# A change to a kernel

A Trainium2 kernel in raw Bass. Each change is traced through the code before it is run; then its result is given, and at the end why.

## The inputs

From the reference program:

~~~python
kernel_name = 'mk_conv_seq_d2_conv_nchw512_r4_034d18'
~~~

The reference program's inputs, by name, type and shape:

~~~text
x: float32 [32, 128, 32, 32]
L0_conv_W_theta: float32 [64, 128]
L0_conv_b_theta: float32 [64]
L0_conv_W_phi: float32 [64, 128]
L0_conv_b_phi: float32 [64]
L0_conv_W_fuse: float32 [128, 128]
L0_conv_b_fuse: float32 [128]
L1_conv_gn_w: float32 [128]
L1_conv_gn_b: float32 [128]
L1_conv_q_w: float32 [128, 128]
L1_conv_q_b: float32 [128]
L1_conv_k_w: float32 [128, 128]
L1_conv_k_b: float32 [128]
L1_conv_v_w: float32 [128, 128]
L1_conv_v_b: float32 [128]
L1_conv_p_w: float32 [128, 128]
L1_conv_p_b: float32 [128]
~~~

## The kernel

This version passes the check below. Parts that the changes do not touch are left out, as marked.

~~~python
from contextlib import ExitStack
import concourse.bass as bass
from concourse import mybir
F32 = mybir.dt.float32
F32R = mybir.dt.float32r
ALU = mybir.AluOpType
ACT = mybir.ActivationFunctionType
AX = mybir.AxisListType
C = 128
D = 64
P = 128
HALF = 512
EPS = 1e-5
GROUPS = 32
SLOTS = 16
PHASE = 8
GROUP = 4
T_LAG = 3
PV_LAG = 7
OUT_LAG = 11
UNITS = {0: "gn1", 1: "gn2", 2: "v2", 3: "v3", 4: "k0", 5: "k1", 6: "q0", 7: "w0", 8: "q1",
         9: "tp0", 10: "w1", 11: "tp1", 12: "w2", 13: "w3", 14: "v0", 15: "v1"}
STAGES = 4
STAGE = {name: n % STAGES for n, name in enumerate(UNITS[s] for s in range(SLOTS) if UNITS[s][0] in "vw")}
H_SLOT = 2
H_LO_SLOTS = (3, 4)
X_SLOT = 7
X_LO_SLOTS = (8, 10)
INS = ["x", "w_theta_t", "w_phi_t", "w_fuse_t", "q_w_t", "k_w_t", "p_w_t", "v_w", "vectors", "ident", "group_avg"]
B_TP, B_FUSE, B_Q, B_K, B_V, B_P, GN_W, GN_B = range(8)
def attention_pair(nc: bass.Bass, x, w_theta_t, w_phi_t, w_fuse_t, q_w_t, k_w_t, p_w_t, v_w, vectors,
                   ident_in, group_avg_in, y):
    NB, _, N = x.shape
    KB = N // P
# ... lines 35 to 59 left out
    def x_at(g):
        i, s = divmod(g, SLOTS)
        return int(s == X_SLOT and -1 <= i <= NB - 2)
    def out0_at(g):
        return int(group_at(g - OUT_LAG + 3) and (g - OUT_LAG) % SLOTS < PHASE)
    def out1_at(g):
        return int(group_at(g - OUT_LAG + 3) and (g - OUT_LAG) % SLOTS >= PHASE)
    def before(what, i, s):
        if isinstance(i, int):
            return sum(what(g) for g in range(-SLOTS, SLOTS * i + s))
        at2, at3 = before(what, 2, s), before(what, 3, s)
        per = at3 - at2
        off = at2 - 2 * per
        return i * per + off if off >= 0 else i * per - (-off)
    def here(what, i, s):
        return bool(what(SLOTS * (i if isinstance(i, int) else 2) + s))
    def or_none(value):
        return max(value, 0) if isinstance(value, int) else value
    def iterations(eng, body, first):
        for i in range(first, 2):
            body(i)
        with eng.Fori(2, NB - 1) as i:
            body(i)
        for i in (NB - 1, NB, NB + 1):
            body(i)
    with ExitStack() as ctx:
        def sb(name, shape, dt=F32):
            return ctx.enter_context(nc.sbuf_tensor(name, shape, dt))
        def ps(name, shape):
            return ctx.enter_context(nc.psum_tensor(name, shape, F32))
        def sem(name):
            return ctx.enter_context(nc.semaphore(name))
        ident = sb("ident_sb", [P, P])
        group_avg = sb("group_avg_sb", [P, P])
        vec = sb("vec", [C, 8])
        vec_ready = sb("vec_ready", [C, 3])
        neg_half = sb("neg_half", [C, 1])
        w_tp = sb("w_tp", [C, C])
        w_f = sb("w_f", [C, C])
        w_q = sb("w_q", [C, C])
        w_k = sb("w_k", [C, C])
        p_t = sb("p_t", [C, C])
        v_n = sb("v_n", [C, C])
        w_pv = sb("w_pv", [C, C])
        w_hl = {n: sb(f"w_{n}_hl", [C, 2, C], F32R) for n in ("tp", "f", "q", "k", "pv")}
        xs = sb("xs", [C, N])
        xr = sb("xr", [C, N])
        x1 = sb("x1", [C, N])
        x1_res = sb("x1_res", [C, N])
        y_sb = sb("y_sb", [C, N])
        x_hi, x_lo = sb("x_hi", [C, N], F32R), sb("x_lo", [C, N], F32R)
        h = sb("h", [C, N])
        h_hi, h_lo = sb("h_hi", [C, N], F32R), sb("h_lo", [C, N], F32R)
        stage = sb("stage", [P, STAGES, 2, 2, C])
        theta2 = sb("theta2", [C, N], F32R)
        phi2 = sb("phi2", [C, 2, N], F32R)
        q_hi, q_lo = sb("q_hi", [C, N], F32R), sb("q_lo", [C, N], F32R)
        k_hi, k_lo = sb("k_hi", [C, N], F32R), sb("k_lo", [C, N], F32R)
        v_hi = [sb(f"v_hi{n}", [P, KB, C], F32R) for n in range(2)]
        v_lo = [sb(f"v_lo{n}", [P, KB, C], F32R) for n in range(2)]
        e = sb("e", [P, 4, N])
        et_hi = [sb(f"et_hi{n}", [P, KB, HALF], F32R) for n in range(2)]
        et_lo = [sb(f"et_lo{n}", [P, KB, HALF], F32R) for n in range(2)]
        neg_max, den, rden = sb("neg_max", [P, 4]), sb("den", [P, 4]), sb("rden", [P, 4])
        stats, mean_var, gmv = sb("stats", [C, 2, 6]), sb("mean_var", [C, 2]), sb("gmv", [C, 2])
        dev, dev2, gvar, gvar_eps, rstd = (sb(n, [C, 1]) for n in ("dev", "dev2", "gvar", "gvar_eps", "rstd"))
        gn_a, gn_t, gn_b = (sb(n, [C, 1]) for n in ("gn_a", "gn_t", "gn_b"))
        s_ps = ps("s_ps", [P, 2, N])
        t_ps = [ps(f"t_ps{n}", [P, HALF]) for n in range(2)]
        o_ps = ps("o_ps", [C, HALF])
        m_ps = ps("m_ps", [C, HALF])
        def first_units(i):
            return isinstance(i, int) and i == -1
# ... lines 133 to 135 left out
        s_wload = sem("other_weights_loaded")
        s_const = sem("constants_set")
        s_scaled = sem("weights_scaled")
        s_wpv = sem("w_pv_product")
        s_wpv_sb = sem("w_pv_copied")
        s_whi = sem("weights_hi")
        s_weights = sem("weights_split")
        s_xs = sem("xs_loaded")
        s_xr = sem("xr_loaded")
        s_copy = [sem(f"x1_res_copied{n}") for n in range(2)]
        s_store = [sem(f"y_stored{n}") for n in range(2)]
        s_scores = sem("scores_ready")
        s_max = sem("neg_max_ready")
        s_exp = sem("exp_ready")
        s_rden = sem("rden_ready")
        s_prob = sem("prob_ready")
        s_tr = sem("transposed")
        s_thi = sem("et_hi_ready")
        s_tlo = sem("et_lo_ready")
        s_pv = sem("value_product_ready")
        s_out = sem("output_taken")
        s_unit = sem("unit_ready")
        s_evac = sem("unit_taken_by_act")
        s_theta = sem("theta_hi_ready")
        s_direct = sem("unit_hi_lo_ready")
        s_phi = sem("phi_twice")
# ... lines 162 to 165 left out
        s_xsplit = sem("x_split")
        s_stats = sem("bn_stats_ready")
        s_mv = sem("mean_var_ready")
        s_dev, s_dev2 = sem("dev_ready"), sem("dev2_ready")
# ... lines 170 to 174 left out
        s_h = sem("h_split")
        block = ctx.enter_context(nc.Block())
        LOADS0 = ((w_tp[:, 0:D], w_theta_t), (w_tp[:, D:C], w_phi_t), (vec[:, :], vectors), (w_f[:, :], w_fuse_t))
        LOADS = ((ident[:, :], ident_in), (p_t[:, :], p_w_t), (v_n[:, :], v_w), (w_q[:, :], q_w_t),
                 (w_k[:, :], k_w_t), (group_avg[:, :], group_avg_in))
        SPLITS = (("tp", w_tp), ("f", w_f), ("q", w_q), ("k", w_k), ("pv", w_pv))
        @block.sync
        def _(sp):
            sp.dma_start(xs[:, :], x[0]).then_inc(s_xs, 16)
# ... lines 184 to 186 left out
                sp.dma_start(dst, src).then_inc(s_wload, 16)
            def batch(t, b):
                return t[b] if isinstance(b, int) else t[bass.ds(b, 1)].rearrange("a c n -> c (a n)")
            def body(i):
                if here(x_at, i, X_SLOT) and not first_units(i):
                    sp.wait_ge(s_xsplit, 2 * before(x_at, i, 0))
                    sp.dma_start(xs[:, :], batch(x, i + 1)).then_inc(s_xs, 16)
                if here(out0_at, i, OUT_LAG):
                    sp.wait_ge(s_out, before(group_at, i, -PHASE))
                    sp.dma_start(xr[:, :], batch(x, i)).then_inc(s_xr, 16)
                for half, s in ((0, OUT_LAG - PHASE), (1, OUT_LAG - PHASE + GROUP)):
                    cols = slice(half * HALF, (half + 1) * HALF)
                    sp.wait_ge(s_out, before(group_at, i, s + 1 - OUT_LAG + 3))
                    if here(out1_at, i, s):
                        sp.dma_start(batch(y, i - 2)[:, cols], y_sb[:, cols]).then_inc(s_store[half], 16)
                    if here(h_at, i, H_SLOT):
                        sp.dma_start(x1_res[:, cols], x1[:, cols]).then_inc(s_copy[half], 16)
                for s in (s for s, name in UNITS.items() if name[0] == "t" and here(tp_at, i, s)):
                    half = int(UNITS[s][-1])
                    cols = slice(half * HALF, (half + 1) * HALF)
                    sp.wait_ge(s_direct, before(direct_at, i, s) + 1)
                    sp.dma_start(phi2[0:D, :, cols].bitcast(F32), phi2[D:C, :, cols].bitcast(F32)).then_inc(s_phi, 16)
            iterations(sp, body, first=-1)
            for half in range(2):
                sp.wait_ge(s_store[half], 16 * NB)
        @block.tensor
        def _(pe):
            pe.wait_ge(s_weights, 2)
            def product(out, terms, start=True, stop=True):
                for n, (lhs_t, rhs) in enumerate(terms):
                    mm = pe.matmul(out, lhs_t, rhs, start=start and n == 0, stop=stop and n == len(terms) - 1)
                return mm
# ... lines 219 to 252 left out
            def values(i, s):
# ... lines 254 to 264 left out
                    pe.wait_ge(s_out, before(group_at, i, first))
                g = first // GROUP % 2
                for kb in (2 * quarter, 2 * quarter + 1):
                    mm = product(o_ps[:, :], [(v_hi[layer][:, kb, :], et_hi[g][:, kb, :]),
                                              (v_lo[layer][:, kb, :], et_hi[g][:, kb, :]),
                                              (v_hi[layer][:, kb, :], et_lo[g][:, kb, :])],
                                 start=kb == 0, stop=kb == KB - 1)
                if quarter == 3:
                    mm.then_inc(s_pv, 1)
            def unit(i, s):
                if not here(unit_at, i, s):
                    return
                name = UNITS[s]
                out = bank(i, s)
                if first_units(i):
                    pe.wait_ge(s_evac, or_none(before(unit_at, i, s) - 1))
                    pe.wait_ge(s_direct, or_none(before(unit_at, i, s) - 1))
                else:
                    pe.wait_ge(s_evac, before(unit_at, i, s))
                    pe.wait_ge(s_direct, before(direct_at, i, s))
                if name == "gn1":
                    pe.wait_ge(s_mv, before(gn1_at, i, s) + 1)
                    mm = pe.matmul(out[:, 0:2], group_avg[:, :], mean_var[:, :], start=True, stop=True)
                elif name == "gn2":
# ... lines 289 to 311 left out
            def body(i):
                for s in range(SLOTS):
                    transposes(i, s, 0)
                    transposes(i, s, 1)
                    scores(i, s, 0)
                    scores(i, s, 1)
                    unit(i, s)
                    values(i, s)
            body(-1)
            pe.wait_ge(s_wload, 16 * len(LOADS))
            pe.wait_ge(s_evac, before(unit_at, 0, 0))
            pe.matmul(o_ps[:, 0:C], v_n[:, :], p_t[:, :], start=True, stop=True)
            pe.matmul(o_ps[:, C:C + 1], p_t[:, :], vec[:, B_V:B_V + 1], start=True, stop=True).then_inc(s_wpv, 1)
            body(0)
            pe.wait_ge(s_weights, len(SPLITS))
            iterations(pe, body, first=1)
        @block.scalar
        def _(act):
# ... lines 330 to 335 left out
            def take_hi(i, s, half):
# ... lines 337 to 339 left out
                if half == 0 and t % GROUP == 0:
                    act.wait_ge(s_pv, or_none(before(group_at, i, t) - 1))
                act.wait_ge(s_tr, 2 * before(tile_at, i, t) + 1 + half)
                cols = slice(t % GROUP * P, (t % GROUP + 1) * P)
                nc.scalar.activation(et_hi[t // GROUP % 2][:, GROUP * half:GROUP * (half + 1), cols],
                                     t_ps[half][:, :].rearrange("k (b q) -> k b q", b=GROUP),
                                     ACT.Copy).then_inc(s_thi, 1)
            def take_unit(i, s):
# ... lines 348 to 364 left out
                                         bias=vec_ready[D:C, 0:1]).then_inc(s_evac, 1)
                elif name[0] in "vw":
                    act.wait_ge(s_split, or_none(before(values_at, i, s) + 1 - STAGES))
                    nc.scalar.activation(stage[:, STAGE[name], :, :, :],
                                         src[:, :].rearrange("p (b t c) -> p b t c", b=2, t=2),
                                         ACT.Copy).then_inc(s_evac, 1)
                else:
                    act.wait_ge(s_scores, before(tile_at, i, 0))
                    cols = slice(int(name[-1]) * HALF, (int(name[-1]) + 1) * HALF)
                    hi, bias = (q_hi, vec_ready[:, 1:2]) if name[0] == "q" else (k_hi, vec[:, B_K:B_K + 1])
                    nc.scalar.activation(hi[:, cols], src[:, :], ACT.Identity, bias=bias).then_inc(s_evac, 1)
            def inputs_hi(i, s):
                if here(h_at, i, s):
# ... lines 378 to 385 left out
            def exponentials(i, s):
# ... lines 387 to 389 left out
                n = before(tile_at, i, s)
                act.wait_ge(s_max, n + 1)
                act.wait_ge(s_tr, or_none(2 * n - 6))
                nc.scalar.activation(e[:, s % 4, :], s_ps[:, s % 2, :], ACT.Exp, bias=neg_max[:, s % 4:s % 4 + 1],
                                     accum_out=den[:, s % 4:s % 4 + 1]).then_inc(s_exp, 1)
            def body(i):
                for s in range(SLOTS):
                    take_hi(i, s, 0)
                    take_hi(i, s, 1)
                    exponentials(i, s)
                    take_unit(i, s)
                    inputs_hi(i, s)
# ... lines 402 to 408 left out
            nc.scalar.activation(vec_ready[:, 2:3], o_ps[:, C:C + 1], ACT.Identity,
                                 bias=vec[:, B_P:B_P + 1]).then_inc(s_scaled, 1)
            act.wait_ge(s_scaled, 6)
            iterations(act, body, first=0)
        @block.vector
        def _(dve):
            def split_weights(n):
                name, w = SPLITS[n]
                nc.vector.tensor_copy(w_hl[name][:, 0, :], w[:, :]).then_inc(s_whi, 1)
                dve.wait_ge(s_whi, n + 1)
                nc.vector.tensor_tensor(w_hl[name][:, 1, :], w[:, :], w_hl[name][:, 0, :].bitcast(F32),
                                        ALU.subtract).then_inc(s_weights, 1)
            dve.wait_ge(s_scaled, 1)
            split_weights(0)
            dve.wait_ge(s_wload0, 16 * len(LOADS0))
            split_weights(1)
            dve.wait_ge(s_scaled, 3)
            def reciprocal(i, s):
                if not here(tile_at, i, s - 2):
                    return
                dve.wait_ge(s_exp, before(tile_at, i, s - 2) + 1)
                c = (s - 2) % 4
                nc.vector.reciprocal(rden[:, c:c + 1], den[:, c:c + 1]).then_inc(s_rden, 1)
            def take_lo(i, s, half):
                t = s - T_LAG
                if not here(tile_at, i, t):
                    return
                dve.wait_ge(s_thi, 2 * before(tile_at, i, t) + 1 + half)
                blocks, cols = slice(GROUP * half, GROUP * (half + 1)), slice(t % GROUP * P, (t % GROUP + 1) * P)
                g = t // GROUP % 2
                nc.vector.tensor_tensor(et_lo[g][:, blocks, cols],
                                        t_ps[half][:, :].rearrange("k (b q) -> k b q", b=GROUP),
                                        et_hi[g][:, blocks, cols].bitcast(F32), ALU.subtract).then_inc(s_tlo, 1)
            def maxima(i, s):
                s = s - 1
                if not here(tile_at, i, s):
                    return
                dve.wait_ge(s_scores, before(tile_at, i, s) + 1)
                nc.vector.tensor_reduce(neg_max[:, s % 4:s % 4 + 1], s_ps[:, s % 2, :], AX.X, ALU.max,
                                        negate=True).then_inc(s_max, 1)
            def outputs(i, s):
                first = s - OUT_LAG
                half = first // GROUP % 2
                cols = slice(half * HALF, (half + 1) * HALF)
                if here(out0_at, i, s):
                    dve.wait_ge(s_pv, before(group_at, i, first) + 1)
                    dve.wait_ge(s_xr, i * 16 + 16)
                    dve.wait_ge(s_h, 2 * before(h_at, i, s))
                    dve.wait_ge(s_hhi, before(h_at, i, s))
                    dve.wait_ge(s_copy[half], 16 * before(h_at, i, s))
                    nc.vector.scalar_tensor_tensor(out=x1[:, cols], in0=o_ps[:, :], scalar=vec[:, B_FUSE:B_FUSE + 1],
                                                   in1=xr[:, cols], op0=ALU.add, op1=ALU.add).then_inc(s_out, 1)
                if here(out1_at, i, s):
                    dve.wait_ge(s_pv, before(group_at, i, first) + 1)
                    n = before(lambda g: out1_at(g) and (g - OUT_LAG) // GROUP % 2 == half, i, s)
                    dve.wait_ge(s_copy[half], 16 * (n + 1))
                    dve.wait_ge(s_store[half], 16 * n)
                    nc.vector.scalar_tensor_tensor(out=y_sb[:, cols], in0=o_ps[:, :], scalar=vec_ready[:, 2:3],
                                                   in1=x1_res[:, cols], op0=ALU.add, op1=ALU.add).then_inc(s_out, 1)
            def statistics(i, s):
                if not here(out0_at, i, s):
                    return
# ... lines 471 to 479 left out
            def unit_lo(i, s):
# ... lines 481 to 488 left out
                                                   scalar=vec_ready[0:D, 0:1], in1=theta2[0:D, cols].bitcast(F32),
                                                   op0=ALU.add, op1=ALU.subtract)
                    hi, lo, bias, rows = phi2[D:C, 0, cols], phi2[D:C, 1, cols], vec_ready[D:C, 0:1], slice(D, C)
                elif name[0] == "q":
                    hi, lo, bias, rows = q_hi[:, cols], q_lo[:, cols], vec_ready[:, 1:2], slice(0, C)
                else:
                    hi, lo, bias, rows = k_hi[:, cols], k_lo[:, cols], vec[:, B_K:B_K + 1], slice(0, C)
                dve.wait_ge(s_evac, before(unit_at, i, s) + 1)
                nc.vector.scalar_tensor_tensor(out=lo, in0=src[rows, :], scalar=bias, in1=hi.bitcast(F32),
                                               op0=ALU.add, op1=ALU.subtract).then_inc(s_direct, 1)
            def body(i):
                for s in range(SLOTS):
                    reciprocal(i, s)
                    maxima(i, s)
                    unit_lo(i, s)
                    outputs(i, s)
                    statistics(i, s)
                    take_lo(i, s, 0)
                    aggregate(i, s)
                    take_lo(i, s, 1)
            body(-1)
            dve.wait_ge(s_scaled, 4)
            split_weights(2)
            dve.wait_ge(s_wload, 16 * len(LOADS))
            split_weights(3)
            dve.wait_ge(s_wpv_sb, 1)
            split_weights(4)
            dve.wait_ge(s_scaled, 6)
            iterations(dve, body, first=0)
        @block.gpsimd
        def _(pool):
            nc.gpsimd.memset(neg_half[:, :], -0.5).then_inc(s_const, 1)
            pool.wait_ge(s_const, 1)
            pool.wait_ge(s_wload0, 16 * len(LOADS0))
            def scaled(*args):
                pool.sem_inc(s_carrier)
                return nc.gpsimd.tensor_scalar(*args)
            def normalise(i, s):
                if not here(tile_at, i, s - 2):
                    return
                pool.wait_ge(s_rden, before(tile_at, i, s - 2) + 1)
                c = (s - 2) % 4
                scaled(e[:, c, :], e[:, c, :], rden[:, c:c + 1], 1.0, ALU.mult,
                                        ALU.mult).then_inc(s_prob, 1)
            def rounded(out, in_, sem):
                scaled(out, in_, 1.0, 1.0, ALU.mult, ALU.mult).then_inc(sem, 1)
            def rest(out, in_, hi, sem):
                nc.gpsimd.tensor_tensor(out, in_, hi.bitcast(F32), ALU.subtract).then_inc(sem, 1)
            def group_norm(i, s):
                if UNITS.get(s) == "gn1" and here(unit_at, i, s):
                    n = before(h_at, i, 0)
# ... lines 540 to 556 left out
            def inputs_lo(i, s):
# ... lines 558 to 562 left out
                if s in H_LO_SLOTS and here(h_at, i, H_SLOT):
                    half = H_LO_SLOTS.index(s)
                    cols = slice(half * HALF, (half + 1) * HALF)
                    pool.wait_ge(s_h32, before(h_at, i, s))
                    pool.wait_ge(s_hhi, before(h_at, i, s))
                    rest(h_lo[:, cols], h[:, cols], h_hi[:, cols], s_h)
                if s in X_LO_SLOTS and here(x_at, i, X_SLOT):
                    half = X_LO_SLOTS.index(s)
                    cols = slice(half * HALF, (half + 1) * HALF)
                    pool.wait_ge(s_xhi, before(x_at, i, s))
                    rest(x_lo[:, cols], xs[:, cols], x_hi[:, cols], s_xsplit)
            def split_values(i, s):
                if not here(values_at, i, s - 1):
                    return
# ... lines 577 to 589 left out
            def body(i):
                for s in range(SLOTS):
                    normalise(i, s)
                    inputs_lo(i, s)
                    split_values(i, s)
                    group_norm(i, s)
            iterations(pool, body, first=-1)
def kernel(x, L0_conv_W_theta, L0_conv_b_theta, L0_conv_W_phi, L0_conv_b_phi, L0_conv_W_fuse, L0_conv_b_fuse,
           L1_conv_gn_w, L1_conv_gn_b, L1_conv_q_w, L1_conv_q_b, L1_conv_k_w, L1_conv_k_b, L1_conv_v_w,
           L1_conv_v_b, L1_conv_p_w, L1_conv_p_b):
# ... lines 600 to 619 left out
    args = [nc.dram_tensor(f"in_{n}", arrays[n].shape, F32, kind="ExternalInput").ap() for n in INS]
    out = nc.dram_tensor("out_y", (nb, c, hh * ww), F32, kind="ExternalOutput").ap()
# ... lines 622 to 625 left out
~~~

## The check

Each version is built for the chip and then run in the instruction-level simulator with its race detector on. The run must end, and the outputs must be finite and agree with the reference within bounds. A version can fail by a data race, a semaphore race, a deadlock, NaN or inf, wrong values, a read of memory that it has not written, or a refusal by the build. The simulator fills memory that was never written with NaN and refuses most reads of bytes that still belong to an earlier tile. The race detector takes semaphore waits and drains, with what follows from them, as order. Queue order serves between TensorE's matmuls and transposes, except in the row-tile case below; on another engine it does not order a compute instruction's write after an earlier compute instruction's read, whatever the distance. It also counts as data races, when nothing orders them, two engines on one PSUM bank and 32-partition quadrant, reads included; two matmuls from different row tiles of one tiling mode into one bank and quadrant; and two Pool instructions in which different Q7 cores both read or both write the same 16 partitions, the cores being counted from each operand's start partition. A wait on an engine's compute instruction covers its earlier compute instructions. Most reads of SBUF or PSUM bytes last written under another tensor's name are refused, padding included.

## Change 1, to the kernel above

~~~diff
--- before.py
+++ after.py
@@ -3,6 +3,7 @@
 from concourse import mybir
 F32 = mybir.dt.float32
 F32R = mybir.dt.float32r
+F16 = mybir.dt.float16
 ALU = mybir.AluOpType
 ACT = mybir.ActivationFunctionType
 AX = mybir.AxisListType
@@ -18,6 +19,10 @@
 T_LAG = 3
 PV_LAG = 7
 OUT_LAG = 11
+E_SCALE = 32768.0
+V_TOP = 16384.0
+BOUND_MIN = 1e-20
+NORM_MAX = 64.0
 UNITS = {0: "gn1", 1: "gn2", 2: "v2", 3: "v3", 4: "k0", 5: "k1", 6: "q0", 7: "w0", 8: "q1",
          9: "tp0", 10: "w1", 11: "tp1", 12: "w2", 13: "w3", 14: "v0", 15: "v1"}
 STAGES = 4
@@ -26,6 +31,11 @@
 H_LO_SLOTS = (3, 4)
 X_SLOT = 7
 X_LO_SLOTS = (8, 10)
+XS_SLOT = 11
+XR_SLOT = 6
+RES_SLOTS = (5, 9)
+BOUND_SLOT = 1
+SCALE_SLOT = 12
 INS = ["x", "w_theta_t", "w_phi_t", "w_fuse_t", "q_w_t", "k_w_t", "p_w_t", "v_w", "vectors", "ident", "group_avg"]
 B_TP, B_FUSE, B_Q, B_K, B_V, B_P, GN_W, GN_B = range(8)
 def attention_pair(nc: bass.Bass, x, w_theta_t, w_phi_t, w_fuse_t, q_w_t, k_w_t, p_w_t, v_w, vectors,
@@ -60,6 +70,17 @@
     def x_at(g):
         i, s = divmod(g, SLOTS)
         return int(s == X_SLOT and -1 <= i <= NB - 2)
+    def xs_at(g):
+        i, s = divmod(g, SLOTS)
+        return int(s == XS_SLOT and -1 <= i <= NB - 3)
+    def bound_at(g):
+        i, s = divmod(g, SLOTS)
+        return int(s == BOUND_SLOT and -1 <= i <= NB - 2)
+    def xr_at(g):
+        i, s = divmod(g, SLOTS)
+        return int(s == XR_SLOT and 0 <= i < NB)
+    def layer1_at(g):
+        return int(g % SLOTS >= PHASE and tile_at(g))
     def out0_at(g):
         return int(group_at(g - OUT_LAG + 3) and (g - OUT_LAG) % SLOTS < PHASE)
     def out1_at(g):
@@ -78,9 +99,9 @@
     def iterations(eng, body, first):
         for i in range(first, 2):
             body(i)
-        with eng.Fori(2, NB - 1) as i:
+        with eng.Fori(2, NB - 2) as i:
             body(i)
-        for i in (NB - 1, NB, NB + 1):
+        for i in (NB - 2, NB - 1, NB, NB + 1):
             body(i)
     with ExitStack() as ctx:
         def sb(name, shape, dt=F32):
@@ -92,7 +113,7 @@
         ident = sb("ident_sb", [P, P])
         group_avg = sb("group_avg_sb", [P, P])
         vec = sb("vec", [C, 8])
-        vec_ready = sb("vec_ready", [C, 3])
+        vec_ready = sb("vec_ready", [C, 5])
         neg_half = sb("neg_half", [C, 1])
         w_tp = sb("w_tp", [C, C])
         w_f = sb("w_f", [C, C])
@@ -113,14 +134,21 @@
         stage = sb("stage", [P, STAGES, 2, 2, C])
         theta2 = sb("theta2", [C, N], F32R)
         phi2 = sb("phi2", [C, 2, N], F32R)
-        q_hi, q_lo = sb("q_hi", [C, N], F32R), sb("q_lo", [C, N], F32R)
-        k_hi, k_lo = sb("k_hi", [C, N], F32R), sb("k_lo", [C, N], F32R)
-        v_hi = [sb(f"v_hi{n}", [P, KB, C], F32R) for n in range(2)]
-        v_lo = [sb(f"v_lo{n}", [P, KB, C], F32R) for n in range(2)]
+        q_hi, q_lo = sb("q_hi", [C, N], F16), sb("q_lo", [C, N], F16)
+        k_hi, k_lo = sb("k_hi", [C, N], F16), sb("k_lo", [C, N], F16)
+        v_hi = [sb(f"v_hi{n}", [P, KB, C], F16) for n in range(2)]
+        v_lo = [sb(f"v_lo{n}", [P, KB, C], F16) for n in range(2)]
         e = sb("e", [P, 4, N])
-        et_hi = [sb(f"et_hi{n}", [P, KB, HALF], F32R) for n in range(2)]
-        et_lo = [sb(f"et_lo{n}", [P, KB, HALF], F32R) for n in range(2)]
+        et = [sb(f"et{n}", [P, GROUP, 2 * KB, P], F16) for n in range(2)]
+        neg_raw = sb("neg_raw", [P, 4])
         neg_max, den, rden = sb("neg_max", [P, 4]), sb("den", [P, 4]), sb("rden", [P, 4])
+        ones = sb("ones", [C, P])
+        w_max, h_abs, h_max = sb("w_max", [C, 4]), sb("h_abs", [C, 2]), sb("h_max", [C, 1])
+        bound_in, bound1 = sb("bound_in", [C, 5]), sb("bound1", [P, 5])
+        sum1, clamped1, scale1 = sb("sum1", [P, 3]), sb("clamped1", [P, 3]), sb("scale1", [P, 3])
+        exp_scale, out_scale = sb("exp_scale", [P, 1]), [sb(f"out_scale{n}", [P, 1]) for n in range(2)]
+        x_max, x_bound = sb("x_max", [C, 1]), sb("x_bound", [C, 1])
+        clamped0, scale0 = sb("clamped0", [P, 1]), sb("scale0", [P, 1])
         stats, mean_var, gmv = sb("stats", [C, 2, 6]), sb("mean_var", [C, 2]), sb("gmv", [C, 2])
         dev, dev2, gvar, gvar_eps, rstd = (sb(n, [C, 1]) for n in ("dev", "dev2", "gvar", "gvar_eps", "rstd"))
         gn_a, gn_t, gn_b = (sb(n, [C, 1]) for n in ("gn_a", "gn_t", "gn_b"))
@@ -142,9 +170,11 @@
         s_weights = sem("weights_split")
         s_xs = sem("xs_loaded")
         s_xr = sem("xr_loaded")
-        s_copy = [sem(f"x1_res_copied{n}") for n in range(2)]
+        s_xr_bias = sem("xr_with_bias")
+        s_copy = [sem(f"x1_res_ready{n}") for n in range(2)]
         s_store = [sem(f"y_stored{n}") for n in range(2)]
         s_scores = sem("scores_ready")
+        s_raw = sem("neg_raw_ready")
         s_max = sem("neg_max_ready")
         s_exp = sem("exp_ready")
         s_rden = sem("rden_ready")
@@ -152,6 +182,14 @@
         s_tr = sem("transposed")
         s_thi = sem("et_hi_ready")
         s_tlo = sem("et_lo_ready")
+        s_w_max, s_h_abs, s_h_max = sem("w_max_ready"), sem("h_abs_ready"), sem("h_max_ready")
+        s_b_abs, s_bound_in = sem("biases_abs_ready"), sem("layer1_bound_terms")
+        s_bound1_ps, s_bound1 = sem("layer1_bound_product"), sem("layer1_bound_copied")
+        s_sum1, s_clamped1, s_scale1 = sem("layer1_bound_sum"), sem("layer1_bound_clamped"), sem("layer1_scales")
+        s_const1, s_w_scaled = sem("layer1_constants"), sem("layer1_weights_scaled")
+        s_xmax, s_xbound = sem("x_max_ready"), sem("x_bound_term")
+        s_bound0_ps, s_clamped0, s_scale0 = sem("layer0_bound_product"), sem("layer0_bound"), sem("layer0_scale")
+        s_oscale0 = sem("layer0_out_scale")
         s_pv = sem("value_product_ready")
         s_out = sem("output_taken")
         s_unit = sem("unit_ready")
@@ -177,7 +215,7 @@
         LOADS0 = ((w_tp[:, 0:D], w_theta_t), (w_tp[:, D:C], w_phi_t), (vec[:, :], vectors), (w_f[:, :], w_fuse_t))
         LOADS = ((ident[:, :], ident_in), (p_t[:, :], p_w_t), (v_n[:, :], v_w), (w_q[:, :], q_w_t),
                  (w_k[:, :], k_w_t), (group_avg[:, :], group_avg_in))
-        SPLITS = (("tp", w_tp), ("f", w_f), ("q", w_q), ("k", w_k), ("pv", w_pv))
+        SPLITS = (("tp", w_tp), ("f", w_f), ("pv", w_pv), ("q", w_q), ("k", w_k))
         @block.sync
         def _(sp):
             sp.dma_start(xs[:, :], x[0]).then_inc(s_xs, 16)
@@ -187,31 +225,39 @@
                 sp.dma_start(dst, src).then_inc(s_wload, 16)
             def batch(t, b):
                 return t[b] if isinstance(b, int) else t[bass.ds(b, 1)].rearrange("a c n -> c (a n)")
-            def body(i):
-                if here(x_at, i, X_SLOT) and not first_units(i):
-                    sp.wait_ge(s_xsplit, 2 * before(x_at, i, 0))
-                    sp.dma_start(xs[:, :], batch(x, i + 1)).then_inc(s_xs, 16)
-                if here(out0_at, i, OUT_LAG):
+            def image_loads(i, s):
+                if s == 0 and here(out0_at, i, OUT_LAG):
                     sp.wait_ge(s_out, before(group_at, i, -PHASE))
                     sp.dma_start(xr[:, :], batch(x, i)).then_inc(s_xr, 16)
-                for half, s in ((0, OUT_LAG - PHASE), (1, OUT_LAG - PHASE + GROUP)):
-                    cols = slice(half * HALF, (half + 1) * HALF)
-                    sp.wait_ge(s_out, before(group_at, i, s + 1 - OUT_LAG + 3))
-                    if here(out1_at, i, s):
-                        sp.dma_start(batch(y, i - 2)[:, cols], y_sb[:, cols]).then_inc(s_store[half], 16)
-                    if here(h_at, i, H_SLOT):
-                        sp.dma_start(x1_res[:, cols], x1[:, cols]).then_inc(s_copy[half], 16)
-                for s in (s for s, name in UNITS.items() if name[0] == "t" and here(tp_at, i, s)):
-                    half = int(UNITS[s][-1])
-                    cols = slice(half * HALF, (half + 1) * HALF)
-                    sp.wait_ge(s_direct, before(direct_at, i, s) + 1)
-                    sp.dma_start(phi2[0:D, :, cols].bitcast(F32), phi2[D:C, :, cols].bitcast(F32)).then_inc(s_phi, 16)
+                if here(xs_at, i, s):
+                    sp.wait_ge(s_xsplit, 2 * before(x_at, i, s))
+                    sp.dma_start(xs[:, :], batch(x, i + 2)).then_inc(s_xs, 16)
+            def outputs(i, s):
+                if s not in (OUT_LAG - PHASE, OUT_LAG - PHASE + GROUP) or not here(out1_at, i, s):
+                    return
+                half = s // GROUP
+                cols = slice(half * HALF, (half + 1) * HALF)
+                sp.wait_ge(s_out, before(group_at, i, s + 1 - OUT_LAG + 3))
+                sp.dma_start(batch(y, i - 2)[:, cols], y_sb[:, cols]).then_inc(s_store[half], 16)
+            def phi_copies(i, s):
+                if UNITS[s][0] != "t" or not here(tp_at, i, s):
+                    return
+                half = int(UNITS[s][-1])
+                cols = slice(half * HALF, (half + 1) * HALF)
+                sp.wait_ge(s_direct, before(direct_at, i, s) + 1)
+                sp.dma_start(phi2[0:D, :, cols].bitcast(F32), phi2[D:C, :, cols].bitcast(F32)).then_inc(s_phi, 16)
+            def body(i):
+                for s in range(SLOTS):
+                    image_loads(i, s)
+                    outputs(i, s)
+                    phi_copies(i, s)
             iterations(sp, body, first=-1)
             for half in range(2):
                 sp.wait_ge(s_store[half], 16 * NB)
         @block.tensor
         def _(pe):
             pe.wait_ge(s_weights, 2)
+            pe.wait_ge(s_const, 2)
             def product(out, terms, start=True, stop=True):
                 for n, (lhs_t, rhs) in enumerate(terms):
                     mm = pe.matmul(out, lhs_t, rhs, start=start and n == 0, stop=stop and n == len(terms) - 1)
@@ -265,23 +311,34 @@
                     pe.wait_ge(s_out, before(group_at, i, first))
                 g = first // GROUP % 2
                 for kb in (2 * quarter, 2 * quarter + 1):
-                    mm = product(o_ps[:, :], [(v_hi[layer][:, kb, :], et_hi[g][:, kb, :]),
-                                              (v_lo[layer][:, kb, :], et_hi[g][:, kb, :]),
-                                              (v_hi[layer][:, kb, :], et_lo[g][:, kb, :])],
+                    mm = product(o_ps[:, :], [(v_hi[layer][:, kb, :], et[g][:, :, kb, :]),
+                                              (v_lo[layer][:, kb, :], et[g][:, :, kb, :]),
+                                              (v_hi[layer][:, kb, :], et[g][:, :, KB + kb, :])],
                                  start=kb == 0, stop=kb == KB - 1)
                 if quarter == 3:
                     mm.then_inc(s_pv, 1)
+            def bound(i, s):
+                if not here(bound_at, i, s):
+                    return
+                pe.wait_ge(s_evac, before(unit_at, i, s))
+                pe.wait_ge(s_direct, before(direct_at, i, s))
+                pe.wait_ge(s_xbound, before(bound_at, i, s) + 1)
+                if here(unit_at, i, s):
+                    pe.wait_ge(s_dev2, before(gn1_at, i, s))
+                pe.matmul(m_ps[:, 1:2], ones[:, :], x_bound[:, :], start=True, stop=True).then_inc(s_bound0_ps, 1)
             def unit(i, s):
                 if not here(unit_at, i, s):
                     return
                 name = UNITS[s]
                 out = bank(i, s)
                 if first_units(i):
+                    pe.wait_ge(s_clamped0, before(bound_at, i, s))
                     pe.wait_ge(s_evac, or_none(before(unit_at, i, s) - 1))
                     pe.wait_ge(s_direct, or_none(before(unit_at, i, s) - 1))
                 else:
                     pe.wait_ge(s_evac, before(unit_at, i, s))
                     pe.wait_ge(s_direct, before(direct_at, i, s))
+                    pe.wait_ge(s_clamped0, before(bound_at, i, s))
                 if name == "gn1":
                     pe.wait_ge(s_mv, before(gn1_at, i, s) + 1)
                     mm = pe.matmul(out[:, 0:2], group_avg[:, :], mean_var[:, :], start=True, stop=True)
@@ -315,6 +372,7 @@
                     transposes(i, s, 1)
                     scores(i, s, 0)
                     scores(i, s, 1)
+                    bound(i, s)
                     unit(i, s)
                     values(i, s)
             body(-1)
@@ -322,6 +380,11 @@
             pe.wait_ge(s_evac, before(unit_at, 0, 0))
             pe.matmul(o_ps[:, 0:C], v_n[:, :], p_t[:, :], start=True, stop=True)
             pe.matmul(o_ps[:, C:C + 1], p_t[:, :], vec[:, B_V:B_V + 1], start=True, stop=True).then_inc(s_wpv, 1)
+            pe.wait_ge(s_scaled, 6)
+            pe.wait_ge(s_bound_in, 3)
+            pe.wait_ge(s_b_abs, 2)
+            pe.matmul(o_ps[:, 2 * C:2 * C + 5], ones[:, :], bound_in[:, :], start=True, stop=True).then_inc(s_bound1_ps, 1)
+            pe.wait_ge(s_bound1, 1)
             body(0)
             pe.wait_ge(s_weights, len(SPLITS))
             iterations(pe, body, first=1)
@@ -340,8 +403,7 @@
                 if half == 0 and t % GROUP == 0:
                     act.wait_ge(s_pv, or_none(before(group_at, i, t) - 1))
                 act.wait_ge(s_tr, 2 * before(tile_at, i, t) + 1 + half)
-                cols = slice(t % GROUP * P, (t % GROUP + 1) * P)
-                nc.scalar.activation(et_hi[t // GROUP % 2][:, GROUP * half:GROUP * (half + 1), cols],
+                nc.scalar.activation(et[t // GROUP % 2][:, t % GROUP, GROUP * half:GROUP * (half + 1), :],
                                      t_ps[half][:, :].rearrange("k (b q) -> k b q", b=GROUP),
                                      ACT.Copy).then_inc(s_thi, 1)
             def take_unit(i, s):
@@ -365,13 +427,15 @@
                                          bias=vec_ready[D:C, 0:1]).then_inc(s_evac, 1)
                 elif name[0] in "vw":
                     act.wait_ge(s_split, or_none(before(values_at, i, s) + 1 - STAGES))
+                    if name[0] == "v":
+                        act.wait_ge(s_scale0, before(bound_at, i, 0 if s < SCALE_SLOT else s))
                     nc.scalar.activation(stage[:, STAGE[name], :, :, :],
-                                         src[:, :].rearrange("p (b t c) -> p b t c", b=2, t=2),
-                                         ACT.Copy).then_inc(s_evac, 1)
+                                         src[:, :].rearrange("p (b t c) -> p b t c", b=2, t=2), ACT.Identity,
+                                         scale=scale0[:, 0:1] if name[0] == "v" else scale1[:, 2:3]).then_inc(s_evac, 1)
                 else:
                     act.wait_ge(s_scores, before(tile_at, i, 0))
                     cols = slice(int(name[-1]) * HALF, (int(name[-1]) + 1) * HALF)
-                    hi, bias = (q_hi, vec_ready[:, 1:2]) if name[0] == "q" else (k_hi, vec[:, B_K:B_K + 1])
+                    hi, bias = (q_hi, vec_ready[:, 3:4]) if name[0] == "q" else (k_hi, vec_ready[:, 4:5])
                     nc.scalar.activation(hi[:, cols], src[:, :], ACT.Identity, bias=bias).then_inc(s_evac, 1)
             def inputs_hi(i, s):
                 if here(h_at, i, s):
@@ -390,7 +454,9 @@
                 n = before(tile_at, i, s)
                 act.wait_ge(s_max, n + 1)
                 act.wait_ge(s_tr, or_none(2 * n - 6))
-                nc.scalar.activation(e[:, s % 4, :], s_ps[:, s % 2, :], ACT.Exp, bias=neg_max[:, s % 4:s % 4 + 1],
+                scale = exp_scale[:, 0:1] if s % SLOTS >= PHASE else 1.0
+                nc.scalar.activation(e[:, s % 4, :], s_ps[:, s % 2, :], ACT.Exp, scale=scale,
+                                     bias=neg_max[:, s % 4:s % 4 + 1],
                                      accum_out=den[:, s % 4:s % 4 + 1]).then_inc(s_exp, 1)
             def body(i):
                 for s in range(SLOTS):
@@ -409,6 +475,8 @@
             nc.scalar.activation(vec_ready[:, 2:3], o_ps[:, C:C + 1], ACT.Identity,
                                  bias=vec[:, B_P:B_P + 1]).then_inc(s_scaled, 1)
             act.wait_ge(s_scaled, 6)
+            act.wait_ge(s_const1, 2)
+            act.wait_ge(s_w_scaled, 4)
             iterations(act, body, first=0)
         @block.vector
         def _(dve):
@@ -422,6 +490,17 @@
             split_weights(0)
             dve.wait_ge(s_wload0, 16 * len(LOADS0))
             split_weights(1)
+            def largest(to, of):
+                nc.vector.tensor_reduce(to, of, AX.X, ALU.max, apply_absolute_value=True).then_inc(s_w_max, 1)
+            def absolute(to, of, sem):
+                nc.vector.scalar_tensor_tensor(out=to, in0=of, scalar=-1.0, in1=of, op0=ALU.mult,
+                                               op1=ALU.max).then_inc(sem, 1)
+            largest(w_max[:, 3:4], w_f[:, :])
+            absolute(h_abs[:, :], vec[:, GN_W:GN_B + 1], s_h_abs)
+            dve.wait_ge(s_h_abs, 1)
+            nc.vector.scalar_tensor_tensor(out=h_max[:, :], in0=h_abs[:, 0:1], scalar=NORM_MAX, in1=h_abs[:, 1:2],
+                                           op0=ALU.mult, op1=ALU.add).then_inc(s_h_max, 1)
+            dve.wait_ge(s_h_max, 1)
             dve.wait_ge(s_scaled, 3)
             def reciprocal(i, s):
                 if not here(tile_at, i, s - 2):
@@ -434,37 +513,45 @@
                 if not here(tile_at, i, t):
                     return
                 dve.wait_ge(s_thi, 2 * before(tile_at, i, t) + 1 + half)
-                blocks, cols = slice(GROUP * half, GROUP * (half + 1)), slice(t % GROUP * P, (t % GROUP + 1) * P)
-                g = t // GROUP % 2
-                nc.vector.tensor_tensor(et_lo[g][:, blocks, cols],
+                tile = et[t // GROUP % 2][:, t % GROUP, :, :]
+                nc.vector.tensor_tensor(tile[:, KB + GROUP * half:KB + GROUP * (half + 1), :],
                                         t_ps[half][:, :].rearrange("k (b q) -> k b q", b=GROUP),
-                                        et_hi[g][:, blocks, cols].bitcast(F32), ALU.subtract).then_inc(s_tlo, 1)
+                                        tile[:, GROUP * half:GROUP * (half + 1), :], ALU.subtract).then_inc(s_tlo, 1)
             def maxima(i, s):
                 s = s - 1
                 if not here(tile_at, i, s):
                     return
                 dve.wait_ge(s_scores, before(tile_at, i, s) + 1)
-                nc.vector.tensor_reduce(neg_max[:, s % 4:s % 4 + 1], s_ps[:, s % 2, :], AX.X, ALU.max,
-                                        negate=True).then_inc(s_max, 1)
+                c = s % 4
+                if not here(layer1_at, i, s):
+                    nc.vector.tensor_reduce(neg_max[:, c:c + 1], s_ps[:, s % 2, :], AX.X, ALU.max,
+                                            negate=True).then_inc(s_max, 1)
+                    return
+                nc.vector.tensor_reduce(neg_raw[:, c:c + 1], s_ps[:, s % 2, :], AX.X, ALU.max,
+                                        negate=True).then_inc(s_raw, 1)
+                dve.wait_ge(s_raw, before(layer1_at, i, s) + 1)
+                nc.vector.tensor_scalar(neg_max[:, c:c + 1], neg_raw[:, c:c + 1], exp_scale[:, 0:1], None,
+                                        ALU.mult).then_inc(s_max, 1)
             def outputs(i, s):
                 first = s - OUT_LAG
                 half = first // GROUP % 2
                 cols = slice(half * HALF, (half + 1) * HALF)
                 if here(out0_at, i, s):
                     dve.wait_ge(s_pv, before(group_at, i, first) + 1)
-                    dve.wait_ge(s_xr, i * 16 + 16)
+                    dve.wait_ge(s_xr_bias, before(xr_at, i, s))
+                    dve.wait_ge(s_oscale0, before(xr_at, i, s))
                     dve.wait_ge(s_h, 2 * before(h_at, i, s))
                     dve.wait_ge(s_hhi, before(h_at, i, s))
-                    dve.wait_ge(s_copy[half], 16 * before(h_at, i, s))
-                    nc.vector.scalar_tensor_tensor(out=x1[:, cols], in0=o_ps[:, :], scalar=vec[:, B_FUSE:B_FUSE + 1],
-                                                   in1=xr[:, cols], op0=ALU.add, op1=ALU.add).then_inc(s_out, 1)
+                    dve.wait_ge(s_copy[half], before(h_at, i, s))
+                    nc.vector.scalar_tensor_tensor(out=x1[:, cols], in0=o_ps[:, :], scalar=out_scale[0][:, 0:1],
+                                                   in1=xr[:, cols], op0=ALU.mult, op1=ALU.add).then_inc(s_out, 1)
                 if here(out1_at, i, s):
                     dve.wait_ge(s_pv, before(group_at, i, first) + 1)
                     n = before(lambda g: out1_at(g) and (g - OUT_LAG) // GROUP % 2 == half, i, s)
-                    dve.wait_ge(s_copy[half], 16 * (n + 1))
+                    dve.wait_ge(s_copy[half], n + 1)
                     dve.wait_ge(s_store[half], 16 * n)
-                    nc.vector.scalar_tensor_tensor(out=y_sb[:, cols], in0=o_ps[:, :], scalar=vec_ready[:, 2:3],
-                                                   in1=x1_res[:, cols], op0=ALU.add, op1=ALU.add).then_inc(s_out, 1)
+                    nc.vector.scalar_tensor_tensor(out=y_sb[:, cols], in0=o_ps[:, :], scalar=out_scale[1][:, 0:1],
+                                                   in1=x1_res[:, cols], op0=ALU.mult, op1=ALU.add).then_inc(s_out, 1)
             def statistics(i, s):
                 if not here(out0_at, i, s):
                     return
@@ -489,17 +576,45 @@
                                                    scalar=vec_ready[0:D, 0:1], in1=theta2[0:D, cols].bitcast(F32),
                                                    op0=ALU.add, op1=ALU.subtract)
                     hi, lo, bias, rows = phi2[D:C, 0, cols], phi2[D:C, 1, cols], vec_ready[D:C, 0:1], slice(D, C)
+                    hi_read = hi.bitcast(F32)
                 elif name[0] == "q":
-                    hi, lo, bias, rows = q_hi[:, cols], q_lo[:, cols], vec_ready[:, 1:2], slice(0, C)
+                    hi, lo, bias, rows = q_hi[:, cols], q_lo[:, cols], vec_ready[:, 3:4], slice(0, C)
+                    hi_read = hi
                 else:
-                    hi, lo, bias, rows = k_hi[:, cols], k_lo[:, cols], vec[:, B_K:B_K + 1], slice(0, C)
+                    hi, lo, bias, rows = k_hi[:, cols], k_lo[:, cols], vec_ready[:, 4:5], slice(0, C)
+                    hi_read = hi
                 dve.wait_ge(s_evac, before(unit_at, i, s) + 1)
-                nc.vector.scalar_tensor_tensor(out=lo, in0=src[rows, :], scalar=bias, in1=hi.bitcast(F32),
+                nc.vector.scalar_tensor_tensor(out=lo, in0=src[rows, :], scalar=bias, in1=hi_read,
                                                op0=ALU.add, op1=ALU.subtract).then_inc(s_direct, 1)
+            def values_scale(i, s):
+                n = before(bound_at, i, 0)
+                if s == 0 and here(xr_at, i, XR_SLOT):
+                    dve.wait_ge(s_clamped0, n)
+                    nc.vector.tensor_scalar(out_scale[0][:, :], clamped0[:, :], 1 / E_SCALE, None,
+                                            ALU.mult).then_inc(s_oscale0, 1)
+                if s == 0 and here(bound_at, i, BOUND_SLOT):
+                    dve.wait_ge(s_xs, 16 * (n + 1))
+                    nc.vector.tensor_reduce(x_max[:, :], xs[:, :], AX.X, ALU.max,
+                                            apply_absolute_value=True).then_inc(s_xmax, 1)
+                    dve.wait_ge(s_xmax, n + 1)
+                    dve.wait_ge(s_bound0_ps, n)
+                    nc.vector.tensor_tensor(x_bound[:, :], x_max[:, :], w_max[:, 3:4], ALU.mult).then_inc(s_xbound, 1)
+                if s == BOUND_SLOT + 1 and here(bound_at, i, BOUND_SLOT):
+                    dve.wait_ge(s_bound0_ps, n + 1)
+                    if here(unit_at, i, BOUND_SLOT):
+                        dve.wait_ge(s_evac, before(unit_at, i, BOUND_SLOT) + 1)
+                    dve.wait_ge(s_oscale0, before(xr_at, i, s if isinstance(i, int) and i < 0 else SLOTS))
+                    nc.vector.tensor_scalar(clamped0[:, :], m_ps[:, 1:2], BOUND_MIN, 1 / V_TOP, ALU.max,
+                                            ALU.mult).then_inc(s_clamped0, 1)
+                if s == SCALE_SLOT and here(bound_at, i, BOUND_SLOT):
+                    dve.wait_ge(s_clamped0, n + 1)
+                    dve.wait_ge(s_evac, before(unit_at, i, 4))
+                    nc.vector.reciprocal(scale0[:, :], clamped0[:, :]).then_inc(s_scale0, 1)
             def body(i):
                 for s in range(SLOTS):
                     reciprocal(i, s)
                     maxima(i, s)
+                    values_scale(i, s)
                     unit_lo(i, s)
                     outputs(i, s)
                     statistics(i, s)
@@ -507,18 +622,47 @@
                     aggregate(i, s)
                     take_lo(i, s, 1)
             body(-1)
-            dve.wait_ge(s_scaled, 4)
+            dve.wait_ge(s_scaled, 5)
+            dve.wait_ge(s_wload, 16 * len(LOADS))
+            largest(w_max[:, 0:1], w_q[:, :])
+            largest(w_max[:, 1:2], w_k[:, :])
+            absolute(bound_in[:, 3:4], vec_ready[:, 1:2], s_b_abs)
+            absolute(bound_in[:, 4:5], vec[:, B_K:B_K + 1], s_b_abs)
+            dve.wait_ge(s_wpv_sb, 1)
             split_weights(2)
-            dve.wait_ge(s_wload, 16 * len(LOADS))
+            largest(w_max[:, 2:3], w_pv[:, :])
+            dve.wait_ge(s_w_max, 4)
+            for n in range(3):
+                nc.vector.tensor_tensor(bound_in[:, n:n + 1], w_max[:, n:n + 1], h_max[:, :],
+                                        ALU.mult).then_inc(s_bound_in, 1)
+            dve.wait_ge(s_bound1_ps, 1)
+            nc.vector.tensor_copy(bound1[:, :], o_ps[:, 2 * C:2 * C + 5]).then_inc(s_bound1, 1)
+            dve.wait_ge(s_bound1, 1)
+            nc.vector.tensor_tensor(sum1[:, 0:2], bound1[:, 0:2], bound1[:, 3:5], ALU.add).then_inc(s_sum1, 1)
+            nc.vector.tensor_copy(sum1[:, 2:3], bound1[:, 2:3]).then_inc(s_sum1, 1)
+            dve.wait_ge(s_sum1, 2)
+            nc.vector.tensor_scalar(clamped1[:, :], sum1[:, :], BOUND_MIN, 1 / V_TOP, ALU.max,
+                                    ALU.mult).then_inc(s_clamped1, 1)
+            dve.wait_ge(s_clamped1, 1)
+            nc.vector.reciprocal(scale1[:, :], clamped1[:, :]).then_inc(s_scale1, 1)
+            nc.vector.tensor_tensor(exp_scale[:, :], clamped1[:, 0:1], clamped1[:, 1:2], ALU.mult).then_inc(s_const1, 1)
+            nc.vector.tensor_scalar(out_scale[1][:, :], clamped1[:, 2:3], 1 / E_SCALE, None,
+                                    ALU.mult).then_inc(s_const1, 1)
+            dve.wait_ge(s_scale1, 1)
+            dve.wait_ge(s_const1, 2)
+            for n, to, of in ((0, w_q[:, :], w_q[:, :]), (1, w_k[:, :], w_k[:, :]),
+                              (0, vec_ready[:, 3:4], vec_ready[:, 1:2]), (1, vec_ready[:, 4:5], vec[:, B_K:B_K + 1])):
+                nc.vector.tensor_scalar(to, of, scale1[:, n:n + 1], None, ALU.mult).then_inc(s_w_scaled, 1)
+            dve.wait_ge(s_w_scaled, 4)
             split_weights(3)
-            dve.wait_ge(s_wpv_sb, 1)
             split_weights(4)
             dve.wait_ge(s_scaled, 6)
             iterations(dve, body, first=0)
         @block.gpsimd
         def _(pool):
             nc.gpsimd.memset(neg_half[:, :], -0.5).then_inc(s_const, 1)
-            pool.wait_ge(s_const, 1)
+            nc.gpsimd.memset(ones[:, :], 1.0).then_inc(s_const, 1)
+            pool.wait_ge(s_const, 2)
             pool.wait_ge(s_wload0, 16 * len(LOADS0))
             def scaled(*args):
                 pool.sem_inc(s_carrier)
@@ -528,12 +672,23 @@
                     return
                 pool.wait_ge(s_rden, before(tile_at, i, s - 2) + 1)
                 c = (s - 2) % 4
-                scaled(e[:, c, :], e[:, c, :], rden[:, c:c + 1], 1.0, ALU.mult,
+                scaled(e[:, c, :], e[:, c, :], rden[:, c:c + 1], E_SCALE, ALU.mult,
                                         ALU.mult).then_inc(s_prob, 1)
+            def residuals(i, s):
+                if here(xr_at, i, s):
+                    n = before(xr_at, i, s)
+                    pool.wait_ge(s_xr, 16 * (n + 1))
+                    scaled(xr[:, :], xr[:, :], 1.0, vec[:, B_FUSE:B_FUSE + 1], ALU.mult, ALU.add).then_inc(s_xr_bias, 1)
+                if s in RES_SLOTS and here(h_at, i, H_SLOT):
+                    half = RES_SLOTS.index(s)
+                    cols = slice(half * HALF, (half + 1) * HALF)
+                    pool.wait_ge(s_out, before(group_at, i, OUT_LAG - PHASE + GROUP * half + 1 - OUT_LAG + 3))
+                    scaled(x1_res[:, cols], x1[:, cols], 1.0, vec_ready[:, 2:3], ALU.mult,
+                           ALU.add).then_inc(s_copy[half], 1)
             def rounded(out, in_, sem):
                 scaled(out, in_, 1.0, 1.0, ALU.mult, ALU.mult).then_inc(sem, 1)
             def rest(out, in_, hi, sem):
-                nc.gpsimd.tensor_tensor(out, in_, hi.bitcast(F32), ALU.subtract).then_inc(sem, 1)
+                nc.gpsimd.tensor_tensor(out, in_, hi, ALU.subtract).then_inc(sem, 1)
             def group_norm(i, s):
                 if UNITS.get(s) == "gn1" and here(unit_at, i, s):
                     n = before(h_at, i, 0)
@@ -565,12 +720,12 @@
                     cols = slice(half * HALF, (half + 1) * HALF)
                     pool.wait_ge(s_h32, before(h_at, i, s))
                     pool.wait_ge(s_hhi, before(h_at, i, s))
-                    rest(h_lo[:, cols], h[:, cols], h_hi[:, cols], s_h)
+                    rest(h_lo[:, cols], h[:, cols], h_hi[:, cols].bitcast(F32), s_h)
                 if s in X_LO_SLOTS and here(x_at, i, X_SLOT):
                     half = X_LO_SLOTS.index(s)
                     cols = slice(half * HALF, (half + 1) * HALF)
                     pool.wait_ge(s_xhi, before(x_at, i, s))
-                    rest(x_lo[:, cols], xs[:, cols], x_hi[:, cols], s_xsplit)
+                    rest(x_lo[:, cols], xs[:, cols], x_hi[:, cols].bitcast(F32), s_xsplit)
             def split_values(i, s):
                 if not here(values_at, i, s - 1):
                     return
@@ -593,6 +748,7 @@
                     inputs_lo(i, s)
                     split_values(i, s)
                     group_norm(i, s)
+                    residuals(i, s)
             iterations(pool, body, first=-1)
 def kernel(x, L0_conv_W_theta, L0_conv_b_theta, L0_conv_W_phi, L0_conv_b_phi, L0_conv_W_fuse, L0_conv_b_fuse,
            L1_conv_gn_w, L1_conv_gn_b, L1_conv_q_w, L1_conv_q_b, L1_conv_k_w, L1_conv_k_b, L1_conv_v_w,
~~~

### Trace

**Step 1. The hunks in order.**
- Constants: `F16`, scales, slot numbers.
- Index functions: `xs_at`, `bound_at`, `xr_at`, `layer1_at`. The loop is `Fori(2, NB - 2)` with one more peeled trip.
- Buffers: `vec_ready` gets 5 columns; `q_*`, `k_*`, `v_*` become F16; `et_hi`/`et_lo` merge into `et`; small bound and scale buffers are added.
- Semaphores: added for those. `s_copy` now counts by 1.
- `SPLITS`: `pv` moves before `q`, `k`.
- SP: per-slot order. The x1_res DMA is gone and `xs` loads at slot 11.
- PE: `et` operands, `bound` into `m_ps[:, 1:2]`, `s_clamped0` waits, a setup matmul into `o_ps[:, 256:261]`.
- ACT: `et` writes, stage scaling, Exp scale.
- DVE: bounds, scaled maxima, new output form, `values_scale`, weight scaling.
- Pool: `ones`, `E_SCALE`, `residuals`, `rest` without bitcast.

**Step 2. Setup: can the waits cycle?** DVE raises `s_weights` to 2, then computes `w_max[:, 3:4]`, `h_abs`, `h_max`, waiting on `s_h_abs` and `s_h_max`. The second wait also covers the earlier `w_max` write. After body(-1) it waits for `s_scaled` 5, the loads and `s_wpv_sb` 1, none of which needs later DVE work on the printed lines. PE waits `s_scaled` 6, `s_bound_in` 3, `s_b_abs` 2, then writes `o_ps`. ACT's last `o_ps` read carries that sixth increment, so the bank is free. DVE copies and raises `s_bound1`, and PE holds body(0) until then. ACT waits `s_w_scaled` 4, which DVE reaches without ACT. No cycle. The ACT lines for increments 1 to 5 are partly left out.

**Step 3. Setup: same-engine hazards.** `bound_in` waits `s_w_max` 4. `sum1`, `clamped1`, `scale1` and `exp_scale` each follow a wait. The in-place writes of `w_q` and `w_k` follow `largest` on the same queue; `s_w_max` ≥ 4 and later waits cover those reads. `split_weights(3)` follows `s_w_scaled` 4. `SPLITS` index 2 is `pv`, so `s_whi` 3 matches. Closed.

**Step 4. The bound in iteration -1.** DVE slot 0: n = 0, waits `s_xs` 16, reduces, waits `s_xmax` 1, writes `x_bound`. PE slot 1 waits `s_xbound` 1, writes `m_ps[:, 1:2]`. DVE slot 2 waits `s_bound0_ps` 1; the `s_oscale0` wait is `before(xr_at, -1, 2)` = 0. `ones` is covered by `s_const` 2. At slot 12 `s_clamped0` 1 is met and `scale0` is written. ACT's v0 at slot 14 waits `before(bound_at, -1, 14)` = 1.

**Step 5. The bound in a middle trip, i = 2.** n = 3. Slot 0 writes `out_scale[0]` from clamped0 number 3, belonging to image 2, which iteration 2 outputs. Slot 2 waits `s_oscale0` ≥ `before(xr_at, 2, 16)` = 3, already raised at slot 0, so the overwrite of `clamped0` follows that read and the older reciprocal. `x_bound` is rewritten only after `s_bound0_ps` ≥ 3. `x_max` is rewritten after slot 12 of the previous trip waited on `s_clamped0`, whose instruction comes after the old read.

Does slot 12 overwrite `scale0` while ACT reads it? `dve.wait_ge(s_evac, before(unit_at, i, 4))` covers v2 and v3. At i = NB-1 no bound runs, while `out_scale` waits NB, the total from -1 to NB-2.

**Step 6. PSUM bank of `m_ps`.** Could `bound` meet gn1 or gn2 there? PE waits `s_evac` over gn1, `s_direct`, and `s_dev2`. gn2 is issued after it on PE. DVE's clamp waits `before(unit_at, i, BOUND_SLOT) + 1`, so gn2's evacuation is done, and every unit from slot 2 waits `s_clamped0`. At i = 0, without gn units, slot 2 is held likewise. gn2's columns and `bank` are left out; nothing printed conflicts. ACT's evacuation of gn2 needs DVE only up to slot 1's `maxima`, placed before slot 2's `values_scale`, so no cycle shows.

**Step 7. `xs` reuse.** DVE now also reads `xs`, yet SP's reload waits only `s_xsplit`. At i = -1 no unit precedes slot 7, so ACT and Pool need not follow `x_max`. But SP runs `phi_copies(-1, 9)` before `image_loads(-1, 11)`, and that waits `s_direct` +1, a DVE instruction after `x_max`. A wait on an engine's compute instruction covers its earlier compute instructions, so the read is ordered. Load counts: x[0], then x[i+2] at trips -1 to NB-3, so trip i's 16·(n+1) = 16·(i+2) is met.

**Step 8. `x1_res` and `xr` on Pool.** For i, half 0, Pool slot 5 waits `before(group_at, i, -4)`, which includes the group output at slot 3 of trip i; half 1 at slot 9 includes slot 7. Those cover the last reads of `x1_res` and the writes of `x1`. DVE's next `x1` write waits `s_copy[half]` ≥ `before(h_at, i, s)`; the reader of `x1_res` waits n+1. For `xr`, SP waits for the prior image's outputs, Pool waits 16(i+1), DVE waits `s_xr_bias` i+1. `vec_ready[:, 2:3]` reaches Pool through `s_out`, since DVE waited `s_scaled` 6.

**Step 9. `out_scale[0]` write after read.** Its slot 0 write follows the output at slot 15 of the previous trip on the same DVE queue, where queue order is not enough. The statistics that follow the slot 15 output read `x1` just written, and need a completion wait on it; the Trainium skill says the drain alone does not make a same-engine read-after-write safe. The waiting line is in left-out text, so this stays the softest point.

**Step 10. `neg_raw` and Exp.** Tile c's `neg_raw` is read by the scaling, and the next tile's `s_raw` wait covers that read before the column returns four tiles later. For slot 0, s - 1 = -1 gives g % 16 = 15, layer 1, as intended. ACT and DVE pick the same layer.

**Step 11. Values and operands.** Normalised e is at most 32768, below the fp16 limit. q, k, v are bounded by 16384; the group of 4096 elements has normalised magnitude at most 64 = `NORM_MAX`. q and k are scaled by 1/clamped1, and `exp_scale` multiplies the two back. `out_scale` divides by `E_SCALE` and restores V. hi plus lo keeps about 22 bits. `rest` loses its bitcast; both printed F32R callers add it. `et[g][:, :, kb, :]` is 4 × 128 = 512 columns, in the output's order. F16 is written to SBUF only, so the PSUM narrow-write rule is not met. The Identity activation without a bias, and the `None` second scalar, rest on builder defaults that are not shown.

**Step 12. Weighing.** No fault was found on the printed lines. The riskiest new access is DVE's read of `xs` against SP's reload, closed by `sp.wait_ge(s_direct, before(direct_at, i, s) + 1)` at slot 9. The `out_scale[0]` rewrite is second. The forecast is that the version will pass.

Verdict before the run: it passes the check (chance of passing: 75 in 100).

### Result

The version passed the check. It also gave the right result on a Trainium2 chip.

## Why change 1 passed

A near version failed with a data race:

~~~text
PsumBankConflict: PSUM bank conflict (core 0): DVE READ(m_ps) and the earlier Activation READ(m_ps) both use PSUM bank 7, partitions 0-31, and nothing orders them: the earlier instruction is Activation instruction #50 and engine DVE is only synchronized with Activation instructions through #49.
Prior Instruction I-2971 : ACT Activation wait:S[unit_ready]>=12 out=[dt.float32@gvar_set:[[1, 128], [1, 1]]] in=[dt.float32@m_ps_set:[[512, 128], [1, 1]], dt.float32@gmv_set+1:[[2, 128], [1, 1]], 1, 0] func=ActivationFunctionType.Identity  update:S[unit_taken_by_act]++1
[cut]
~~~

From that version to this one:

~~~diff
--- before.py
+++ after.py
@@ -603,5 +603,5 @@
                     dve.wait_ge(s_bound0_ps, n + 1)
                     if here(unit_at, i, BOUND_SLOT):
-                        dve.wait_ge(s_unit, before(unit_at, i, BOUND_SLOT) + 1)
+                        dve.wait_ge(s_evac, before(unit_at, i, BOUND_SLOT) + 1)
                     dve.wait_ge(s_oscale0, before(xr_at, i, s if isinstance(i, int) and i < 0 else SLOTS))
                     nc.vector.tensor_scalar(clamped0[:, :], m_ps[:, 1:2], BOUND_MIN, 1 / V_TOP, ALU.max,
~~~

The easiest place to break was bank 7, `m_ps`. `bound` writes `m_ps[:, 1:2]` in slot 1, gn2 uses the same bank, and ACT reads gn2's result out of it while DVE's new clamp reads `m_ps[:, 1:2]` for `clamped0`.

The columns may differ, but the rule counts bank and 32-partition quadrant, reads included. The PSUM page of the Trainium skill says so and measures ScalarE-read against VectorE-read as a collision.

The clamp's `dve.wait_ge(s_evac, before(unit_at, i, BOUND_SLOT) + 1)` keeps them apart: `s_evac` is raised by ACT's evacuation itself.

The near version waited on `s_unit`, which says only that PE has finished the unit. That frees ACT and DVE together. Its message names the pair: ACT instruction I-2971, gated by `unit_ready` at 12, reads `m_ps`, writes `gvar` and raises `unit_taken_by_act`; DVE, reading `m_ps`, is synchronised with ACT only through #49, while that read is #50. Waiting for `unit_taken_by_act` includes it.

On the PE side, `bound` waits `s_evac`, `s_direct` and `s_dev2`, and later units wait `s_clamped0`. No chip run of the near version is shown; the passing one gave the right result on a chip.

The trace in hindsight. The forecast was right. Step 6 decided it: it took the clamp's `s_evac` wait as proof that gn2's evacuation is done, the exact point where the near version raced. One clause of step 2 is false as written: DVE does not reach `s_w_scaled` 4 "without ACT", since it waits for `s_scaled` 5 and for `s_bound1_ps`, whose matmul waits for `s_scaled` 6 and so for ACT's printed increment. ACT gives that increment before its own wait on `s_w_scaled`, so the step's conclusion of no cycle stands. Step 9 left the `out_scale[0]` rewrite open, since the ordering text is left out; the passing run, with the race detector on, settles that it is ordered. The builder defaults doubted in step 11 were accepted. Steps 6 and 7 rested partly on left-out `bank`, `unit_at` and `tp_at`.

To carry over. When a new read by one engine enters a PSUM bank that another engine also reads, check that its wait covers that engine's earlier read, as the wait on the evacuation semaphore does here, and not merely the matmul, even when the columns differ.
